# A change to a kernel

A Trainium2 kernel in raw Bass for eight cores. Each change is traced through the code before it is run; then its result is given, and at the end why.

## The inputs

From the reference program:

~~~python
kernel_name = 'mk_seq_postln_d1_jaxref_1024_6d45a6'
def setup_inputs(seed: int = 0):
    np.random.seed(seed)
    _w = jnp.asarray
    def _L0_attn_setup():
        import jax, jax.numpy as jnp
        import numpy as np
        B, S, D = (4, 2048, 1024)
        key = jax.random.key(seed)
        k1, k2 = jax.random.split(key)
        x = jax.random.normal(k1, (B, S, D), dtype=jnp.float32)
        W = jax.random.normal(k2, (2 * D, D), dtype=jnp.float32) * 0.02
        return {'x': x, 'W': W}
    _L0_attn_in = _L0_attn_setup()
    def _L0_ffn_setup():
        import jax, jax.numpy as jnp
        import numpy as np
        D_IN, D_HID = (1024, 4096)
        def _ternary(key, shape):
            return jax.random.randint(key, shape, -1, 2).astype(jnp.float32)
        def _tlin(x, w, s):
            return jnp.einsum('bsi,oi->bso', x, w) * s
        key = jax.random.key(seed)
        ks = jax.random.split(key, 12)
        inv = lambda fan: 1.0 / np.sqrt(fan).astype(np.float32)
        return {'x': jax.random.normal(ks[0], (4, 2048, D_IN), dtype=jnp.float32), 'w1_w': _ternary(ks[1], (D_HID, D_IN)), 'w1_s': jax.random.uniform(ks[2], (D_HID,), dtype=jnp.float32) * inv(D_IN), 'w2_w': _ternary(ks[3], (D_HID, D_IN)), 'w2_s': jax.random.uniform(ks[4], (D_HID,), dtype=jnp.float32) * inv(D_IN), 'h1_w': _ternary(ks[5], (D_HID, D_HID)), 'h1_s': jax.random.uniform(ks[6], (D_HID,), dtype=jnp.float32) * inv(D_HID), 'h2_w': _ternary(ks[7], (D_HID, D_HID)), 'h2_s': jax.random.uniform(ks[8], (D_HID,), dtype=jnp.float32) * inv(D_HID), 'w3_w': _ternary(ks[9], (D_IN, D_HID)), 'w3_s': jax.random.uniform(ks[10], (D_IN,), dtype=jnp.float32) * inv(D_HID)}
    _L0_ffn_in = _L0_ffn_setup()
    _d = {
        "L0_attn_x": _L0_attn_in["x"],
        "L0_attn_W": _L0_attn_in["W"],
        "L0_ffn_w1_w": _L0_ffn_in["w1_w"],
        "L0_ffn_w1_s": _L0_ffn_in["w1_s"],
        "L0_ffn_w2_w": _L0_ffn_in["w2_w"],
        "L0_ffn_w2_s": _L0_ffn_in["w2_s"],
        "L0_ffn_h1_w": _L0_ffn_in["h1_w"],
        "L0_ffn_h1_s": _L0_ffn_in["h1_s"],
        "L0_ffn_h2_w": _L0_ffn_in["h2_w"],
        "L0_ffn_h2_s": _L0_ffn_in["h2_s"],
        "L0_ffn_w3_w": _L0_ffn_in["w3_w"],
        "L0_ffn_w3_s": _L0_ffn_in["w3_s"],
    }
    _x0 = _d["L0_attn_x"]
    _d["L0_attn_x"] = jax.random.normal(jax.random.fold_in(jax.random.key(seed), 1), (2, 8192, 1024), dtype=_x0.dtype)
    del _x0
    return _d
~~~

## The kernel

This version passes the check below. Parts that the changes do not touch are left out, as marked.

~~~python
import ml_dtypes
import numpy as np
import concourse.bass as bass
import concourse.mybir as mybir
from concourse.bass_utils import run_bass_kernel_spmd
F32 = mybir.dt.float32
BF16 = mybir.dt.bfloat16
Act = mybir.ActivationFunctionType
Alu = mybir.AluOpType
AX = mybir.AxisListType
D = 1024
S = 8192
NSLOT = 16
NEG_BIG = -3.0e38
TAB_LNEXP = 6
TAB_SILU = 18
TAB_GELU = 10
KB1 = 1024
ITEMS = [[m for m in range(NSLOT) if m >= 2 * j] for j in range(8)]
PAIRS = [(j, m) for j, ms in enumerate(ITEMS) for m in ms]
NPAIR = len(PAIRS)
LAST_PAIR = [max(p for p in range(NPAIR) if PAIRS[p][0] == j) for j in range(8)]
FIRST = [j == 0 for j, m in PAIRS]
DIAG = [j == m // 2 for j, m in PAIRS]
HALVES = [1 if (DIAG[p] and PAIRS[p][1] % 2 == 0) else 2 for p in range(NPAIR)]
PREV = [max([q for q in range(p) if PAIRS[q][1] == PAIRS[p][1]], default=-1) for p in range(NPAIR)]
UPD = [sum(not f for f in FIRST[:p]) for p in range(NPAIR + 1)]
FIN = [sum(DIAG[:p]) for p in range(NPAIR + 1)]
FINAL_PAIR = [p for p in range(NPAIR) if DIAG[p]]
BLOCKS = [4 * h for h in HALVES]
BY_DMA = [n // 2 if p >= 4 and PAIRS[p][0] < 6 else 0 for p, n in enumerate(BLOCKS)]
NPB = 4
LAG = 3
PT_DMAS = [sum(BY_DMA[x] for x in range(p % NPB, p + 1, NPB)) for p in range(NPAIR)]
PIECES = ([("xq", 1, o, o + 2) for o in (0, 2, 4, 6)]
          + [("xq", q, o, o + 4) for q in (2, 3) for o in (0, 4)]
          + [(k, 2 * j + c, h) for j in range(8) for k in ("xt", "xk") for c in (0, 1) for h in (0, 1)]
          + [("wv", q) for q in range(4)])
NX = len(PIECES)
PIECES += [x for t in range(2) for x in (
    [("up", t, c) for c in range(32)]
    + [("h", t, g, i, q) for g in range(2) for i in range(16) for q in range(4)]
    + [("dn", t, oh, ch) for oh in range(2) for ch in range(8)])]
AT = {x: n for n, x in enumerate(PIECES)}
NLD = 8
NRAW = 3
KEPT = [x[0] == "dn" and x[2] == 1 and x[3] >= 4 for x in PIECES]
RING = [n for n in range(NX, len(PIECES)) if not KEPT[n]]
RING_AT = {n: k for k, n in enumerate(RING)}
DOWN_MM = 8 * 12 + 8
NEGM_C, ALPHA_C, RS_C = 0, NPAIR, 2 * NPAIR
NMT_C = 3 * NPAIR
L_C = NMT_C + 4
LINV_C = L_C + 16
BN_C = LINV_C + 16
MV_C = BN_C + 12 * 8
LNV_C = MV_C + 2 * 16
RSTD_C = LNV_C + 16
NB_C = RSTD_C + 16
EPS_C = NB_C + 16
ST_COLS = (EPS_C + 2 + 7) // 8 * 8
M5, M4, M3, M2, M1, M7, M6 = range(7)
W_FORM = [("add", 2), ("raw", 1), ("raw", 2), ("add", 0), ("add", 1), ("sub", 1), ("sub", 0)]
PLACE = [(0, 1, 2, 3), (0, 4, 5, 3)]
A12, A11, A22, A21 = range(4)
A_FORM = [("raw", A22), ("sub", 1), ("sub", 0), ("raw", A11), ("add", 1), ("add", 2), ("add", 0)]
PLAIN = (16, 48)
PLAIN_TILES = [((2, A12), (3, A22)), ((0, A11), (1, A21)), ((2, A11), (3, A21)), ((0, A12), (1, A22))]
def products(r):
    return 4 if r in PLAIN else 7
def forms_before(r):
    return r - sum(1 for x in PLAIN if x < r)
def piece_count(w):
    r, q = divmod(w, 4)
    return 4 * sum(products(x) for x in range(r)) + (q + 1) * products(r)
UP7 = tuple(range(3, 30, 2))
def seven_before(g):
    t, c = divmod(g, 32)
    return t * len(UP7) + sum(1 for x in UP7 if x < c)
def up_count(g):
    return 2 * g + 5 * seven_before(g)
def gates(g):
    return g + seven_before(g)
UP_BASE = [0]
for _c in range(31):
    UP_BASE.append(UP_BASE[-1] + (8 if _c in UP7 else 4))
UP_BEFORE = {}
# ... lines 88 to 93 left out
SUB_AT = [max(2 * i + 1, 10 + i) if i < 15 else 31 for i in range(16)]
FORMS_AT = {61: 0, 62: 1, 64: 2, 65: 3}
SCL_O = 0
ST_O = 512
IDB_O = ST_O + 4 * ST_COLS
RQ_O = IDB_O + 256
A_O = RQ_O + 32 * KB1
B_O = A_O + 64 * KB1
C_O = B_O + 64 * KB1
W_O = C_O + 16 * KB1
SUM_O = W_O + 4 * KB1 * NRAW
TMP_O = SUM_O + 10 * KB1
END_O = TMP_O + 6 * KB1
class KB:
    def __init__(self):
        nc = bass.Bass("TRN2", target_bir_lowering=False)
        self.nc = nc
        def din(name, shape, dtype=F32):
            return nc.dram_tensor(name, shape, dtype, kind="ExternalInput").ap()
# ... lines 113 to 125 left out
        self.outd = nc.dram_tensor("out", [NSLOT, 128, 1024], F32, kind="ExternalOutput").ap()
        self.d_x1r = nc.dram_tensor("x1rows", [128, NSLOT, 1024], BF16, kind="Internal").ap()
        self.ps = nc.alloc_psum_tensor("ps", [128, 4096], F32).ap()
        self.pst = []
        for b in range(4, 8):
            nc.psum_base = b
            self.pst.append(nc.alloc_psum_tensor(f"pst{b}", [128, 1024], BF16).ap())
        arena = nc.alloc_sbuf_tensor("arena", [128, END_O], mybir.dt.uint8)
        base = nc.lookup_mloc(arena).addr
        def at(name, off, shape, dtype):
            return nc.alloc_sbuf_tensor_at(name, shape, dtype, offset=base + off).ap()
# ... lines 137 to 160 left out
        self.z = at("z", RQ_O, [128, 8, 1024], F32)
        self.psb = [at(f"psb{i}", (C_O + 2 * i * KB1) if i < 3 else SUM_O, [128, 1024], BF16) for i in range(NPB)]
        self.ptb = [at(f"ptb{i}", (C_O + 6 * KB1 if i < 2 else SUM_O - 2 * KB1) + 2 * i * KB1, [128, 1024], BF16)
                    for i in range(NPB)]
        self.dm = at("dm", C_O + 10 * KB1, [128, 512], BF16)
        self.idf = at("idf", C_O + 11 * KB1, [128, 128], F32)
# ... lines 167 to 177 left out
        names = (
            "small eps first0 first1 first2 first3 first4 first5 first6 first7 first_v first_a cast_id ld0 ld1 ld2 ld3 ld4 ld5 ld6 ld7 q_mm q_ev_a q_ev_v "
            "s_mm t_mm o_mm rmax negm alpha expd pt_ev pt_dma0 pt_dma1 pt_dma2 pt_dma3 acc lsum linv norm "
            "xq_ld0 xq_ld1 f_t f_pt f_mm f_y f_bn f_mv f_lnv f_rstd f_nb f_x1 xt_mm xt_ev rows_st late x1_ld "
            "up_mm ucopied ucomb usum xform silu gate fadd0 fsub0 fadd1 fsub1 wsum h_mm copied comb gelu dn_mm z_mul z_add z_bn z_mv z_lnv z_rstd z_nb z_last z_out store").split()
        self.s = {n: nc.alloc_semaphore(name=n) for n in names}
    def load_table(self, e, idx):
        e.add_instruction(mybir.InstLoadActFuncSet(
            name=self.nc.get_next_instruction_name(), act_func_set_id=idx, ins=[], outs=[]))
    def col(self, c, n=1):
        return self.st[:, c:c + n]
    def piece(self, x):
        k = x[0]
        if k == "xq":
            return self.d_xq[x[1], x[2] // 4][:, x[2] % 4:x[2] % 4 + x[3] - x[2], :]
        if k == "wv":
            return self.d_wv[x[1]].rearrange("p a f -> p (a f)")
        if k == "xt":
            return self.d_xt[x[1], x[2]].rearrange("p a f -> p (a f)")
        if k == "xk":
            return self.d_xk[x[1], x[2]].rearrange("p a f -> p (a f)")
        if k == "up":
            return self.d_up[x[2]].rearrange("p b k f -> p (b k f)")
        if k == "h":
            return self.d_h[x[2]][x[3], x[4]].rearrange("p b k f -> p (b k f)")
        return self.d_dn[x[2], x[3]].rearrange("p a f -> p (a f)")
    def wait_cast(self, e, x):
        n = AT[x]
        e.wait_ge(self.s[f"ld{n % NLD}"], 16 * (n // NLD + 1))
    def weights(self, x):
        n = AT[x]
        return self.wl[x[3] - 4] if KEPT[n] else self.wb[RING_AT[n] % NRAW]
    def wait_weight_used(self, e, x):
        s = self.s
        if x[0] == "up":
            e.wait_ge(s["up_mm"], up_count(32 * x[1] + x[2] + 1))
        elif x[0] == "h":
            e.wait_ge(s["h_mm"], piece_count(128 * x[1] + 64 * x[2] + 4 * x[3] + x[4]))
        else:
            e.wait_ge(s["dn_mm"], DOWN_MM * x[1] + 8 * (8 * x[2] + x[3] + 1))
    def sync_program(self, e):
        s = self.s
        for o in range(8):
            if o >= 3:
                e.wait_ge(s[f"first{o - 3}"], 32)
            e.dma_start(out=self.xqf[o][:], in_=self.d_xq[0, o // 4][:, o % 4, :]).then_inc(s[f"first{o}"], 16)
            e.dma_start(out=self.wkf[o][:], in_=self.d_wk[o // 2][:, o % 2, :]).then_inc(s[f"first{o}"], 16)
        for p in range(NPAIR):
            if not BY_DMA[p]:
                continue
            e.wait_ge(s["expd"], p + 1)
            if p >= NPB:
                e.wait_ge(s["o_mm"], p - NPB + 1)
            for q in range(BLOCKS[p] - BY_DMA[p], BLOCKS[p]):
                e.dma_start(out=self.ptb[p % NPB][:, q * 128:(q + 1) * 128],
                            in_=self.psb[p % NPB][:, q * 128:(q + 1) * 128],
                            transpose=True).then_inc(s[f"pt_dma{p % NPB}"], 16)
        for m in range(NSLOT):
            e.wait_ge(s["f_x1"], m + 1)
            e.dma_start(out=self.d_x1r[:, m, :], in_=self.x1[:, m, :]).then_inc(s["rows_st"], 16)
        e.wait_ge(s["rows_st"], 16 * NSLOT)
        for t in range(2):
            e.wait_ge(s["h_mm"], piece_count(128 * t + 127))
            e.dma_start(out=self.x1r[:], in_=self.d_x1r[:, 8 * t:8 * t + 8, :]).then_inc(s["late"], 16)
            e.dma_start(out=self.s3[:], in_=self.d_s3).then_inc(s["late"], 16)
            if t == 0:
                for m in range(8):
                    for dd in range(8):
                        e.dma_start(out=self.x1fm[:, dd, m * 128:(m + 1) * 128],
                                    in_=self.d_x1r[:, 8 + m, dd * 128:(dd + 1) * 128],
                                    transpose=True).then_inc(s["x1_ld"], 16)
            for q in range(8):
                if q < 7:
                    e.wait_ge(s["z_out"], 7 * t + q + 1)
                else:
                    e.wait_ge(s["z_last"], t + 1)
                e.dma_start(out=self.outd[8 * t + q], in_=self.z[:, q, :]).then_inc(s["store"], 16)
        e.wait_ge(s["store"], 16 * NSLOT)
    def gpsimd_program(self, e):
        s = self.s
        for n, x in enumerate(PIECES):
            src = self.piece(x)
            if n >= NLD:
                e.wait_ge(s[f"ld{n % NLD}"], 16 * (n // NLD))
            k = x[0]
            if k == "xq":
                dst = self.xqb[:, x[1], x[2]:x[3], :]
                if n == 0:
                    e.wait_ge(s["first5"], 32)
            elif k == "xt":
                dst = self.rxt[x[1] % 4][:, 4 * x[2]:4 * x[2] + 4, :]
                src = src.rearrange("p (a f) -> p a f", a=4)
                if x == ("xt", 1, 0):
                    e.wait_ge(s["first_v"], 16)
                    e.wait_ge(s["first_a"], 8)
                if x[1] >= 4:
                    e.wait_ge(s["s_mm"], LAST_PAIR[x[1] // 2 - 2] + 1)
            elif k == "xk":
                dst = self.rxk[x[1] % 4][:, 2 * x[2]:2 * x[2] + 2, :]
                src = src.rearrange("p (a f) -> p a f", a=2)
                if x[1] >= 4:
                    e.wait_ge(s["o_mm"], LAST_PAIR[x[1] // 2 - 2] + 1)
            elif k == "wv":
                e.wait_ge(s["norm"], 4)
                dst = self.wvb[:, 2 * x[1]:2 * x[1] + 2, :]
                src = src.rearrange("p (a f) -> p a f", a=2)
            else:
                dst = self.weights(x)[:]
                if KEPT[n]:
                    e.wait_ge(s["h_mm"], piece_count(128 * x[1] + 127))
                elif RING_AT[n] >= NRAW:
                    self.wait_weight_used(e, PIECES[RING[RING_AT[n] - NRAW]])
            e.dma_start(out=dst, in_=src).then_inc(s[f"ld{n % NLD}"], 16)
    def first_differences(self, e, t, i):
        s = self.s
        e.wait_ge(s["gate"], gates(32 * t + 2 * i + 2))
        if t == 0:
            e.wait_ge(s["rows_st"], 16 * NSLOT)
        else:
            e.wait_ge(s["store"], 16 * 8)
        e.tensor_sub(out=self.fsub[:, :, i, :], in0=self.hid[:, 0:2, i, :], in1=self.hid[:, 2:4, i, :]
                     ).then_inc(s["fsub0"], 1)
    def wait_second_forms(self, e, t, i):
        s = self.s
        e.wait_ge(s["h_mm"], piece_count(128 * t + 60 + i // 4))
        e.wait_ge(s["gelu"], 4 * (32 * t + i + 1))
    def second_differences(self, e, t, i):
        s = self.s
        place = PLACE[1]
        self.wait_second_forms(e, t, i)
        e.tensor_sub(out=self.fsub[:, 0, i, :], in0=self.hid[:, place[A12], i, :], in1=self.hid[:, place[A22], i, :]
                     ).then_inc(s["fsub1"], 1)
        e.tensor_sub(out=self.fsub[:, 1, i, :], in0=self.hid[:, place[A11], i, :], in1=self.hid[:, place[A21], i, :]
                     ).then_inc(s["fsub1"], 1)
    def scores(self, e, p):
        s, ps = self.s, self.ps
        j, m = PAIRS[p]
        b0 = 2 * (p % 2)
        if p == 0:
            e.wait_ge(s["q_ev_a"], 16)
            e.wait_ge(s["q_ev_v"], 16)
            e.wait_ge(s["cast_id"], 1)
        if p >= 2:
            e.wait_ge(s["expd"], p - 1)
        for h in range(HALVES[p]):
            self.wait_cast(e, ("xt", 2 * j + h, 1))
            masked = DIAG[p] and h == HALVES[p] - 1
            for dk in range(8):
                i = e.matmul(ps[:, (b0 + h) * 512:(b0 + h + 1) * 512], self.qp[:, m, dk, :],
                             self.rxt[(2 * j + h) % 4][:, dk, :], start=(dk == 0), stop=(dk == 7 and not masked))
            if masked:
                i = e.matmul(ps[:, (b0 + h) * 512:(b0 + h + 1) * 512], self.idb[:], self.dm[:],
                             start=False, stop=True)
        i.then_inc(s["s_mm"], 1)
    def transposes(self, e, p):
        s = self.s
        e.wait_ge(s["expd"], p + 1)
        if p >= 2:
            e.wait_ge(s["pt_ev"], p - 1)
        for q in range(BLOCKS[p] - BY_DMA[p]):
            i = e.transpose(self.pst[2 + p % 2][:, q * 128:(q + 1) * 128],
                            self.psb[p % NPB][:, q * 128:(q + 1) * 128], self.idb[:])
        i.then_inc(s["t_mm"], 1)
    def values(self, e, p):
        s, ps = self.s, self.ps
        j, m = PAIRS[p]
        e.wait_ge(s["pt_ev"], p + 1)
        if p >= 1:
            e.wait_ge(s["acc"], p)
        nk = 4 * HALVES[p]
        for h in range(HALVES[p]):
            self.wait_cast(e, ("xk", 2 * j + h, 1))
        for oh in range(2):
            for k in range(nk):
                if oh == 0 and k == nk - BY_DMA[p]:
                    e.wait_ge(s[f"pt_dma{p % NPB}"], 16 * PT_DMAS[p])
                i = e.matmul(ps[:, (4 + oh) * 512:(5 + oh) * 512], self.ptb[p % NPB][:, k * 128:(k + 1) * 128],
                             self.rxk[(2 * j + k // 4) % 4][:, k % 4, oh * 512:(oh + 1) * 512],
                             start=(k == 0), stop=(k == nk - 1))
        i.then_inc(s["o_mm"], 1)
    def x1_transposes(self, e, m):
        s = self.s
        e.wait_ge(s["f_x1"], m + 1)
        if m >= 2:
            e.wait_ge(s["xt_ev"], m - 1)
        for dd in range(8):
            i = e.transpose(self.pst[m % 2][:, dd * 128:(dd + 1) * 128],
                            self.x1[:, m, dd * 128:(dd + 1) * 128], self.idb[:])
        i.then_inc(s["xt_mm"], 1)
    def px_transposes(self, e, m):
        s = self.s
        e.wait_ge(s["norm"], m + 1)
        if m >= 2:
            e.wait_ge(s["f_pt"], m - 1)
        for dd in range(8):
            i = e.transpose(self.pst[2 + m % 2][:, dd * 128:(dd + 1) * 128],
                            self.px[:, m, dd * 128:(dd + 1) * 128], self.idb[:])
        i.then_inc(s["f_t"], 1)
    def tensor_program(self, e):
        s, ps = self.s, self.ps
        for qc in range(2):
            for o in range(8):
                if qc == 0:
                    e.wait_ge(s["first_v"], 2 * o + 2)
                    e.wait_ge(s["first_a"], o + 1)
                else:
                    self.wait_cast(e, ("xq", 1, o // 2 * 2, o // 2 * 2 + 2))
                for i in range(8):
                    if qc == 1 and o == 0:
                        e.wait_ge(s["q_ev_v" if i % 2 else "q_ev_a"], i // 2 + 1)
                    x = e.matmul(ps[:, i * 512:(i + 1) * 512], self.wkb[:, o, i * 128:(i + 1) * 128],
                                 self.xqb[:, qc, o, :], start=(o == 0), stop=(o == 7))
                    if o == 7:
                        x.then_inc(s["q_mm"], 1)
        for qc in range(2, 4):
            self.wait_cast(e, ("xq", qc, 0, 4))
            self.wait_cast(e, ("xq", qc, 4, 8))
            for i in range(8):
                e.wait_ge(s["q_ev_v" if i % 2 else "q_ev_a"], 4 * (qc - 1) + i // 2 + 1)
                for o in range(8):
                    x = e.matmul(ps[:, i * 512:(i + 1) * 512], self.wkb[:, o, i * 128:(i + 1) * 128],
                                 self.xqb[:, qc, o, :], start=(o == 0), stop=(o == 7))
                x.then_inc(s["q_mm"], 1)
        for k in range(NPAIR + LAG):
            if k < NPAIR:
                self.scores(e, k)
            if 1 <= k <= NPAIR:
                self.transposes(e, k - 1)
            if k == NPAIR + LAG - 1:
                e.wait_ge(s["pt_ev"], NPAIR - 1)
                self.px_transposes(e, 0)
            if k >= LAG:
                self.values(e, k - LAG)
        e.wait_ge(s["pt_ev"], NPAIR)
        for m in range(NSLOT):
            if m + 1 < NSLOT:
                self.px_transposes(e, m + 1)
            e.wait_ge(s["f_pt"], m + 1)
            if m == 0:
                self.wait_cast(e, ("wv", 3))
                e.wait_ge(s["expd"], NPAIR)
            if m >= 2:
                e.wait_ge(s["f_y"], m - 1)
            for oh in range(2):
                b = 2 * (m % 2) + oh
                for dd in range(8):
                    i = e.matmul(ps[:, b * 512:(b + 1) * 512], self.pxt[m % 2][:, dd, :],
                                 self.wvb[:, dd, oh * 512:(oh + 1) * 512], start=(dd == 0), stop=(dd == 7))
            i.then_inc(s["f_mm"], 1)
            if 4 <= m < 12:
                if m == 4:
                    e.wait_ge(s["acc"], NPAIR)
                self.x1_transposes(e, m - 4)
        for t in range(2):
            for c in range(32):
                g = 32 * t + c
                self.wait_cast(e, ("up", t, c))
                if c == 0 and t == 0:
                    e.wait_ge(s["xt_ev"], 8)
                    e.wait_ge(s["f_y"], NSLOT)
                elif c == 0:
                    e.wait_ge(s["x1_ld"], 16 * 64)
                    e.wait_ge(s["z_mul"], 12)
                elif c == 1 and t == 0:
                    e.wait_ge(s["f_pt"], 16)
                elif c == 1:
                    e.wait_ge(s["z_mul"], 16)
                self.up_products(e, t, c)
            for g in range(2):
                for i in range(16):
                    for q in range(4):
                        self.seven_products(e, t, g, i, q)
            for oh in range(2):
                for ch in range(8 if oh == 0 else 4):
                    self.wait_cast(e, ("dn", t, oh, ch))
                    if oh == 0:
                        e.wait_ge(s["gelu"], 4 * (32 * t + 16 + 2 * ch + 2))
                    for tc in range(8):
                        if ch == 0 and oh == 0:
                            self.wait_bank(e, 7 * 32 * (t + 1) + tc)
                        elif ch == 0:
                            e.wait_ge(s["z_mul"], 16 * t + tc + 1)
                        self.last_products(e, t, oh, ch, tc).then_inc(s["dn_mm"], 1)
            for tc in range(8):
                for ch in range(4, 8):
                    if tc == 0:
                        self.wait_cast(e, ("dn", t, 1, ch))
                    x = self.last_products(e, t, 1, ch, tc)
                x.then_inc(s["dn_mm"], 1)
    def last_products(self, e, t, oh, ch, tc):
        wt = self.weights(("dn", t, oh, ch)).rearrange("p (a f) -> p a f", a=4)
        for dl in range(4):
            h = self.hid[:, 2 * (dl % 2) + tc // 4, 2 * ch + dl // 2, :]
            x = e.matmul(self.ps[:, tc * 512:(tc + 1) * 512], h[:, (tc % 4) * 128:(tc % 4 + 1) * 128], wt[:, dl, :],
                         start=(ch == 0 and dl == 0), stop=(ch == 7 and dl == 3))
        return x
    def up_bank(self, c, j):
        b = (UP_BASE[c] + j) % 8
        return self.ps[:, b * 512:(b + 1) * 512]
    def wait_up_bank(self, e, t, c, j):
        s = self.s
        before = UP_BEFORE[c, j]
        if before is None:
            return
        x, i = before
        g = 32 * t + x
        f = seven_before(g)
# ... lines 485 to 539 left out
    def seven_products(self, e, t, g, i, q):
        s, ps = self.s, self.ps
        hp = 128 * t + 64 * g + 4 * i + q
        raw = self.weights(("h", t, g, i, q)).rearrange("p (b k f) -> p b k f", b=4, k=4)
        r = 32 * t + 16 * g + i
        self.wait_cast(e, ("h", t, g, i, q))
        if i == 0 and g == 1:
            e.wait_ge(s["gelu"], 4 * (32 * t + 4 * q + 4))
        if r in PLAIN:
            self.plain_products(e, r, q, raw, PLACE[g])
            return
        e.wait_ge(s["wsum"], 2 * (4 * forms_before(r) + q + 1))
        if i == 0 and g == 0:
            e.wait_ge(s["gate"], gates(32 * t + 8 * q + 8))
            e.wait_ge(s["fadd0"], 16 * t + 4 * q + 4)
            e.wait_ge(s["fsub0"], 16 * t + 4 * q + 4)
        elif i <= 1 and g == 1:
            e.wait_ge(s["fadd1"], 3 * (16 * t + 4 * q + 4))
            e.wait_ge(s["fsub1"], 2 * (16 * t + 4 * q + 4))
        for j in range(7):
            n = 7 * (32 * t + 16 * g + i) + j
            if q == 0 and i == 0 and g == 0:
                e.wait_ge(s["silu"], gates(32 * (t + 1) - (1 if n % 8 < 4 else 0)))
                e.wait_ge(s["gate"], gates(32 * (t + 1) - (1 if n % 8 < 4 else 0)))
# ... lines 564 to 571 left out
            for k in range(4):
                x = e.matmul(ps[:, (n % 8) * 512:(n % 8 + 1) * 512], wf[:, wi, k, :], af[:, ai, 4 * q + k, :],
                             start=(q == 0 and k == 0), stop=(q == 3 and k == 3))
            x.then_inc(s["h_mm"], 1)
    def plain_products(self, e, r, q, raw, place):
        s = self.s
        for j in range(4):
            if q == 0:
                self.wait_bank(e, 7 * r + j)
            for b, (wi, ai) in enumerate(PLAIN_TILES[j]):
                for k in range(4):
                    x = e.matmul(self.bank(r, j), raw[:, wi, k, :], self.hid[:, place[ai], 4 * q + k, :],
                                 start=(q == 0 and k == 0 and b == 0), stop=(q == 3 and k == 3 and b == 1))
            x.then_inc(s["h_mm"], 1)
    def bank(self, r, j):
        b = (7 * r + j) % 8
        return self.ps[:, b * 512:(b + 1) * 512]
    def wait_product(self, e, r, j):
        e.wait_ge(self.s["h_mm"], piece_count(4 * r + 3) - products(r) + j + 1)
    def scale_result(self, e, t, oh, tc):
        s = self.s
        zz = self.z[:, tc, oh * 512:(oh + 1) * 512]
        e.wait_ge(s["dn_mm"], DOWN_MM * t + (56 if oh == 0 else 96) + tc + 1)
        e.tensor_mul(out=zz, in0=self.ps[:, tc * 512:(tc + 1) * 512],
                     in1=self.s3[:, oh * 512:(oh + 1) * 512]).then_inc(s["z_mul"], 1)
    def sum_result(self, e, t, oh, tc):
        s = self.s
        k = 16 * t + 8 * oh + tc
        zz = self.z[:, tc, oh * 512:(oh + 1) * 512]
        e.wait_ge(s["z_mul"], k + 1)
        e.tensor_add(out=zz, in0=zz, in1=self.x1r[:, tc, oh * 512:(oh + 1) * 512]).then_inc(s["z_add"], 1)
        e.wait_ge(s["z_add"], k + 1)
        e.bn_stats(out=self.col(BN_C + 12 * tc + 6 * oh, 6), in_=zz).then_inc(s["z_bn"], 1)
    def weight_sums(self, e, t, hp):
        s = self.s
        g, i, q = hp // 64, hp // 4 % 16, hp % 4
        raw = self.weights(("h", t, g, i, q)).rearrange("p (b k f) -> p b k f", b=4, k=4)
        self.wait_cast(e, ("h", t, g, i, q))
        if hp >= 2:
            before = hp - 2
            while (32 * t + before // 4) in PLAIN:
                before -= 2
            e.wait_ge(s["h_mm"], piece_count(128 * t + before))
        e.tensor_add(out=self.wadd[hp % 2][:], in0=raw[:, 0:3], in1=raw[:, 1:4]).then_inc(s["wsum"], 1)
        e.tensor_sub(out=self.wsub[hp % 2][:], in0=raw[:, 0:2], in1=raw[:, 2:4]).then_inc(s["wsum"], 1)
    def up_sums(self, e, t, c):
        s = self.s
        raw = self.weights(("up", t, c)).rearrange("p (b k f) -> p b k f", b=4, k=4)
        self.wait_cast(e, ("up", t, c))
        if c - 2 in UP7:
            e.wait_ge(s["up_mm"], up_count(32 * t + c - 1))
        e.tensor_add(out=self.wadd[0][:], in0=raw[:, 0:3], in1=raw[:, 1:4]).then_inc(s["usum"], 1)
        e.tensor_sub(out=self.wsub[0][:], in0=raw[:, 0:2], in1=raw[:, 2:4]).then_inc(s["usum"], 1)
    def x1_forms(self, e, t):
# ... lines 626 to 638 left out
        for k in range(4):
            if k == 3 and t == 1:
                e.wait_ge(s["store"], 16 * 8)
            e.tensor_sub(out=self.xsub2[k], in0=x11[:, k], in1=x21[:, k]).then_inc(s["xform"], 1)
    def wait_up(self, e, g, j):
        e.wait_ge(self.s["up_mm"], up_count(g) + j + 1)
# ... lines 645 to 702 left out
    def first_sums(self, e, t, i):
        s = self.s
        e.wait_ge(s["gate"], gates(32 * t + 2 * i + 2))
        e.tensor_add(out=self.fadd[:, :, i, :], in0=self.hid[:, 0:3, i, :], in1=self.hid[:, 1:4, i, :]
                     ).then_inc(s["fadd0"], 1)
    def second_sums(self, e, t, i):
        s = self.s
        self.wait_second_forms(e, t, i)
        for k, (u, v) in enumerate(((A12, A11), (A11, A22), (A22, A21))):
            e.tensor_add(out=self.fadd[:, k, i, :], in0=self.hid[:, PLACE[1][u], i, :],
                         in1=self.hid[:, PLACE[1][v], i, :]).then_inc(s["fadd1"], 1)
    def vector_program(self, e):
        s, ps = self.s, self.ps
        e.memset(self.eps4, 2.5e-6).then_inc(s["eps"], 1)
        e.memset(self.eps1, 1.0e-5).then_inc(s["eps"], 1)
        for o in range(8):
            e.wait_ge(s[f"first{o}"], 32)
            e.tensor_copy(out=self.xqb[:, 0, o, :], in_=self.xqf[o][:]).then_inc(s["first_v"], 1)
            e.tensor_copy(out=self.wkb[:, o, 0:512], in_=self.wkf[o][:, 0:512]).then_inc(s["first_v"], 1)
        for qc in range(4):
            if qc == 2:
                e.wait_ge(s["small"], 16 * 3)
                e.tensor_copy(out=self.idb[:], in_=self.idf[:]).then_inc(s["cast_id"], 1)
            for i in (1, 3, 5, 7):
                e.wait_ge(s["q_mm"], qc * 8 + i + 1)
                e.tensor_copy(out=self.qp[:, 4 * qc:4 * qc + 4, i, :],
                              in_=ps[:, i * 512:(i + 1) * 512].rearrange("p (a f) -> p a f", a=4)
                              ).then_inc(s["q_ev_v"], 1)
        for k in range(NPAIR + LAG):
            if k < NPAIR:
                j, m = PAIRS[k]
                w = 512 * HALVES[k]
                b0 = 2 * (k % 2)
                src = ps[:, b0 * 512:b0 * 512 + w]
                e.wait_ge(s["s_mm"], k + 1)
                if FIRST[k]:
                    e.reduce_max(out=self.col(NEGM_C + k), in_=src, axis=AX.X, negate=True).then_inc(s["negm"], 1)
                else:
                    nmt = self.col(NMT_C + k % 4)
                    e.reduce_max(out=nmt, in_=src, axis=AX.X, negate=True).then_inc(s["rmax"], 1)
                    e.wait_ge(s["rmax"], UPD[k] + 1)
                    e.tensor_scalar(out=self.col(NEGM_C + k), in0=nmt, scalar1=self.col(NEGM_C + PREV[k]),
                                    scalar2=None, op0=Alu.min).then_inc(s["negm"], 1)
            if k >= LAG:
                p = k - LAG
                j, m = PAIRS[p]
                src = ps[:, 4 * 512:6 * 512]
                e.wait_ge(s["o_mm"], p + 1)
                e.wait_ge(s["expd"], p + 1)
                if FIRST[p]:
                    e.tensor_copy(out=self.oacc[:, m, :], in_=src).then_inc(s["acc"], 1)
                else:
                    al = self.col(ALPHA_C + p)
                    e.wait_ge(s["acc"], PREV[p] + 1)
                    e.scalar_tensor_tensor(out=self.oacc[:, m, :], in0=self.oacc[:, m, :], scalar=al, in1=src,
                                           op0=Alu.mult, op1=Alu.add).then_inc(s["acc"], 1)
                    lp = self.col(L_C + m) if not FIRST[PREV[p]] else self.col(RS_C + PREV[p])
                    if UPD[p] >= 1:
                        e.wait_ge(s["lsum"], UPD[p])
                    e.scalar_tensor_tensor(out=self.col(L_C + m), in0=lp, scalar=al, in1=self.col(RS_C + p),
                                           op0=Alu.mult, op1=Alu.add).then_inc(s["lsum"], 1)
                if DIAG[p]:
                    lf = self.col(L_C + m) if not FIRST[p] else self.col(RS_C + p)
                    if not FIRST[p]:
                        e.wait_ge(s["lsum"], UPD[p + 1])
                    e.reciprocal(out=self.col(LINV_C + m), in_=lf).then_inc(s["linv"], 1)
        for m in range(NSLOT + 1):
            if m < NSLOT:
                b = 2 * (m % 2)
                y = self.y[m % 3]
                e.wait_ge(s["f_mm"], m + 1)
                e.wait_ge(s[f"xq_ld{m % 2}"], 16 * (m // 2 + 1))
                if m >= 3:
                    e.wait_ge(s["f_x1"], m - 2)
                e.scalar_tensor_tensor(out=y[:], in0=ps[:, b * 512:(b + 2) * 512], scalar=0.5, in1=self.xqt[m % 2][:],
                                       op0=Alu.mult, op1=Alu.add).then_inc(s["f_y"], 1)
                bn = BN_C + 12 * (m % 2)
                e.wait_ge(s["f_y"], m + 1)
                e.bn_stats(out=self.col(bn, 6), in_=y[:, 0:512]).then_inc(s["f_bn"], 1)
                e.bn_stats(out=self.col(bn + 6, 6), in_=y[:, 512:1024]).then_inc(s["f_bn"], 1)
                e.wait_ge(s["f_bn"], 2 * m + 2)
                e.bn_aggr(out=self.col(MV_C + 2 * m, 2), in_=self.col(bn, 12)).then_inc(s["f_mv"], 1)
            if m >= 1:
                q = m - 1
                e.wait_ge(s["f_rstd"], q + 1)
                e.scalar_tensor_tensor(out=self.col(NB_C + q), in0=self.col(MV_C + 2 * q), scalar=-1.0,
                                       in1=self.col(RSTD_C + q), op0=Alu.mult, op1=Alu.mult).then_inc(s["f_nb"], 1)
        for t in range(2):
            for c in range(32):
                g = 32 * t + c
                if c == 31:
                    e.wait_ge(s["up_mm"], up_count(32 * t + max(UP7) + 1))
                    self.weight_sums(e, t, 0)
                if c == 0 and t == 0:
                    e.wait_ge(s["f_x1"], NSLOT)
                    e.wait_ge(s["f_pt"], NSLOT)
# ... lines 799 to 802 left out
                else:
# ... lines 804 to 806 left out
                    e.scalar_tensor_tensor(out=self.hid[:, 2 * (c % 2):2 * (c % 2) + 2, c // 2, :],
                                           in0=ps[:, b * 512:(b + 2) * 512].rearrange("p (h f) -> p h f", h=2),
                                           scalar=self.scl[:, 1, c:c + 1],
                                           in1=self.s1t.rearrange("p (h f) -> p h f", h=2),
                                           op0=Alu.mult, op1=Alu.mult).then_inc(s["gate"], 1)
                if c == 0:
                    self.x1_forms(e, t)
                    self.up_sums(e, t, min(UP7))
                if c in UP7 and c + 2 in UP7:
                    self.up_sums(e, t, c + 2)
                if c % 2 == 1:
# ... lines 818 to 821 left out
            for hp in range(128):
                r = 32 * t + hp // 4
                if hp == 0:
                    e.wait_ge(s["gate"], gates(32 * (t + 1)))
                if hp + 1 < 128 and 32 * t + (hp + 1) // 4 not in PLAIN:
                    self.weight_sums(e, t, hp + 1)
                if hp % 4 == 3 and r not in PLAIN:
                    self.combine(e, t, r)
                if hp in FORMS_AT:
# ... lines 831 to 852 left out
    def normalise(self, e, m):
        s = self.s
        p = FINAL_PAIR[m]
        e.wait_ge(s["linv"], m + 1)
        e.wait_ge(s["acc"], p + 1)
        e.wait_ge(s["s_mm"], p + 1)
        e.activation(out=self.px[:, m, :], in_=self.oacc[:, m, :], func=Act.Copy,
                     scale=self.col(LINV_C + m)).then_inc(s["norm"], 1)
    def px_copy(self, e, q):
        s = self.s
        e.wait_ge(s["norm"], 10)
        e.wait_ge(s["f_t"], q + 1)
        if q >= 2:
            e.wait_ge(s["f_mm"], q - 1)
        e.copy(out=self.pxt[q % 2].rearrange("p a f -> p (a f)"), in_=self.pst[2 + q % 2][:]).then_inc(s["f_pt"], 1)
    def load_rows(self, e, m):
        s = self.s
        if m < 2:
            e.wait_ge(s["norm"], 9 + m)
        else:
            e.wait_ge(s["f_y"], m - 1)
        e.dma_start(out=self.xqt[m % 2][:], in_=self.d_xqtok[m]).then_inc(s[f"xq_ld{m % 2}"], 16)
    def rstd_of_rows(self, e, m):
        s = self.s
        e.wait_ge(s["f_mv"], m + 1)
        e.activation(out=self.col(LNV_C + m), in_=self.col(MV_C + 2 * m + 1), func=Act.Ln,
                     bias=self.eps4).then_inc(s["f_lnv"], 1)
        e.wait_ge(s["f_lnv"], m + 1)
        e.activation(out=self.col(RSTD_C + m), in_=self.col(LNV_C + m), func=Act.Exp,
                     scale=-0.5).then_inc(s["f_rstd"], 1)
    def scalar_program(self, e):
        s, ps = self.s, self.ps
        self.load_table(e, TAB_LNEXP)
        for o in range(8):
            e.wait_ge(s[f"first{o}"], 32)
            e.copy(out=self.wkb[:, o, 512:1024], in_=self.wkf[o][:, 512:1024]).then_inc(s["first_a"], 1)
        e.dma_start(out=self.idf[:], in_=self.d_id).then_inc(s["small"], 16)
        e.dma_start(out=self.dm[:], in_=self.d_dm).then_inc(s["small"], 16)
        e.dma_start(out=self.scl[:], in_=self.d_scl).then_inc(s["small"], 16)
        for qc in range(4):
            for i in (0, 2, 4, 6):
                e.wait_ge(s["q_mm"], qc * 8 + i + 1)
                e.copy(out=self.qp[:, 4 * qc:4 * qc + 4, i, :],
                       in_=ps[:, i * 512:(i + 1) * 512].rearrange("p (a f) -> p a f", a=4)).then_inc(s["q_ev_a"], 1)
        for k in range(NPAIR + LAG + 1):
            if 1 <= k <= NPAIR:
                p = k - 1
                w = 128 * (BLOCKS[p] - BY_DMA[p])
                e.wait_ge(s["t_mm"], p + 1)
                if p >= NPB:
                    e.wait_ge(s["o_mm"], p - NPB + 1)
                e.copy(out=self.ptb[p % NPB][:, 0:w], in_=self.pst[2 + p % 2][:, 0:w]).then_inc(s["pt_ev"], 1)
            if k < NPAIR:
                w = 512 * HALVES[k]
                b0 = 2 * (k % 2)
                e.wait_ge(s["negm"], k + 1)
                if not FIRST[k]:
                    e.activation(out=self.col(ALPHA_C + k), in_=self.col(NEGM_C + PREV[k]), func=Act.Exp,
                                 scale=-1.0, bias=self.col(NEGM_C + k)).then_inc(s["alpha"], 1)
                if k >= NPB:
                    e.wait_ge(s["t_mm"], k - NPB + 1)
                    if BY_DMA[k - NPB]:
                        e.wait_ge(s[f"pt_dma{k % NPB}"], 16 * PT_DMAS[k - NPB])
                e.activation(out=self.psb[k % NPB][:, 0:w], in_=ps[:, b0 * 512:b0 * 512 + w], func=Act.Exp,
                             bias=self.col(NEGM_C + k), accum_out=self.col(RS_C + k)).then_inc(s["expd"], 1)
            if k == NPAIR + LAG - 2:
                self.load_rows(e, 0)
                self.load_rows(e, 1)
            if k == NPAIR + LAG - 1:
                self.px_copy(e, 0)
            if k > LAG and DIAG[k - LAG - 1]:
                self.normalise(e, PAIRS[k - LAG - 1][1])
        e.wait_ge(s["eps"], 2)
        for m in range(NSLOT + 2):
            if m + 1 < NSLOT:
                self.px_copy(e, m + 1)
            if 1 <= m <= NSLOT:
                self.rstd_of_rows(e, m - 1)
                if m + 1 < NSLOT:
                    self.load_rows(e, m + 1)
            if m >= 2:
                q = m - 2
                e.wait_ge(s["f_nb"], q + 1)
                e.activation(out=self.x1[:, q, :], in_=self.y[q % 3][:], func=Act.Identity,
                             scale=self.col(RSTD_C + q), bias=self.col(NB_C + q)).then_inc(s["f_x1"], 1)
            if 4 <= m < 12:
                self.x1_copy(e, m - 4)
        self.load_table(e, TAB_SILU)
        for t in range(2):
            for c in range(32):
                g = 32 * t + c
                b = 4 * (c % 2)
                self.silu(e, t, c)
            self.load_table(e, TAB_GELU)
            for g in range(2):
                for i in range(16):
                    self.hidden_rows(e, t, g, i)
            self.load_table(e, TAB_LNEXP)
            for q in range(8):
                e.wait_ge(s["z_mv"], 8 * t + q + 1)
                e.activation(out=self.col(LNV_C + q), in_=self.col(MV_C + 2 * q + 1), func=Act.Ln, bias=self.eps1
                             ).then_inc(s["z_lnv"], 1)
                e.wait_ge(s["z_lnv"], 8 * t + q + 1)
                e.activation(out=self.col(RSTD_C + q), in_=self.col(LNV_C + q), func=Act.Exp,
                             scale=-0.5).then_inc(s["z_rstd"], 1)
                if q >= 1:
                    zz = self.z[:, q - 1, :]
                    e.wait_ge(s["z_nb"], 7 * t + q)
                    e.activation(out=zz, in_=zz, func=Act.Identity, scale=self.col(RSTD_C + q - 1),
                                 bias=self.col(NB_C + q - 1)).then_inc(s["z_out"], 1)
            if t == 0:
                self.load_table(e, TAB_SILU)
    def hidden_rows(self, e, t, g, i):
# ... lines 966 to 970 left out
        def gelu(tile, block, after):
            if after:
                e.wait_ge(s["comb"], 8 * f + after)
            row = 2 * i + (1 if block in (A21, A22) else 0)
            e.activation(out=self.hid[:, place[block], i, :], in_=tile, func=Act.Gelu,
                         scale=self.scl[:, 2 + g, row:row + 1]).then_inc(s["gelu"], 1)
        if r in PLAIN:
            e.wait_ge(s["fadd1"], 3 * (16 * t + 1))
            e.wait_ge(s["fsub1"], 2 * (16 * t + 1))
            for j, block in enumerate((A12, A21, A11, A22)):
                self.wait_product(e, r, j)
                gelu(self.bank(r, j), block, 0)
            return
        if i == 0 and g == 0:
            e.wait_ge(s["gate"], gates(32 * (t + 1)))
        if r >= 1:
# ... lines 987 to 997 left out
    def silu(self, e, t, c):
        s, ps = self.s, self.ps
        g = 32 * t + c
        s1 = self.scl[:, 0, c:c + 1]
        if g >= 1:
            e.wait_ge(s["gate"], gates(g))
        if c not in UP7:
            b = UP_BASE[c] % 8
            e.wait_ge(s["up_mm"], up_count(g) + 1)
            e.activation(out=self.s1t[:], in_=ps[:, b * 512:(b + 2) * 512], func=Act.Silu, scale=s1
                         ).then_inc(s["silu"], 1)
            return
# ... lines 1010 to 1020 left out
    def x1_copy(self, e, m):
        s = self.s
        e.wait_ge(s["xt_mm"], m + 1)
        e.copy(out=self.x1fm[:, :, m * 128:(m + 1) * 128],
               in_=self.pst[m % 2].rearrange("p (a f) -> p a f", a=8)).then_inc(s["xt_ev"], 1)
# ... lines 1026 to 1028 left out
            def _(e):
                self.sync_program(e)
            @block.gpsimd
            def _(e):
                self.gpsimd_program(e)
            @block.tensor
            def _(e):
                self.tensor_program(e)
            @block.vector
            def _(e):
                self.vector_program(e)
            @block.scalar
            def _(e):
                self.scalar_program(e)
        return self.nc
def _rows(c):
    return ((4 * np.arange(16) + c)[:, None] * 128 + np.arange(128)[None, :]).reshape(-1)
def _stage_inputs(inp):
    f32 = np.float32
    def arr(name):
        return np.ascontiguousarray(np.asarray(inp[name]), dtype=f32)
    def lay(a, shape, perm):
        return np.ascontiguousarray(a.reshape(shape).transpose(perm))
    x = arr("L0_attn_x")
    W = arr("L0_attn_W")
# ... lines 1054 to 1085 left out
_NC_CACHE = {}
def _get_nc():
    if "nc" not in _NC_CACHE:
        _NC_CACHE["nc"] = KB().build()
    return _NC_CACHE["nc"]
def kernel(**inputs):
    nc = _get_nc()
    in_maps = _stage_inputs(inputs)
    res = run_bass_kernel_spmd(nc, in_maps, core_ids=list(range(8)))
    out = np.zeros((2, S, D), dtype=np.float32)
    for core in range(8):
        b, c = divmod(core, 4)
        out[b, _rows(c)] = res.results[core]["out"].reshape(2048, 1024)
    return out
~~~

## The check

Each version is built for the chip and then run in the instruction-level simulator with its race detector on. The run must end, and the outputs must be finite and agree with the reference within bounds. A version can fail by a data race, a semaphore race, a deadlock, NaN or inf, wrong values, a read of memory that it has not written, or a refusal by the build. The simulator fills memory that was never written with NaN and refuses most reads of bytes that still belong to an earlier tile.

## Change 1, to the kernel above

~~~diff
--- before.py
+++ after.py
@@ -28,9 +28,12 @@
 FIN = [sum(DIAG[:p]) for p in range(NPAIR + 1)]
 FINAL_PAIR = [p for p in range(NPAIR) if DIAG[p]]
 BLOCKS = [4 * h for h in HALVES]
-BY_DMA = [n // 2 if p >= 4 and PAIRS[p][0] < 6 else 0 for p, n in enumerate(BLOCKS)]
+BY_SP = [n // 2 if p >= 4 and PAIRS[p][0] < 6 else 0 for p, n in enumerate(BLOCKS)]
+BY_ACT = [n // 2 for n in BY_SP]
+BY_DMA = [a + b for a, b in zip(BY_SP, BY_ACT)]
 NPB = 4
 LAG = 3
+O_BANK = [{NPAIR - 3: 0, NPAIR - 2: 2}.get(p, 4) for p in range(NPAIR)]
 PT_DMAS = [sum(BY_DMA[x] for x in range(p % NPB, p + 1, NPB)) for p in range(NPAIR)]
 PIECES = ([("xq", 1, o, o + 2) for o in (0, 2, 4, 6)]
           + [("xq", q, o, o + 4) for q in (2, 3) for o in (0, 4)]
@@ -228,7 +231,7 @@
             e.wait_ge(s["expd"], p + 1)
             if p >= NPB:
                 e.wait_ge(s["o_mm"], p - NPB + 1)
-            for q in range(BLOCKS[p] - BY_DMA[p], BLOCKS[p]):
+            for q in range(BLOCKS[p] - BY_SP[p], BLOCKS[p]):
                 e.dma_start(out=self.ptb[p % NPB][:, q * 128:(q + 1) * 128],
                             in_=self.psb[p % NPB][:, q * 128:(q + 1) * 128],
                             transpose=True).then_inc(s[f"pt_dma{p % NPB}"], 16)
@@ -342,8 +345,13 @@
         s, ps = self.s, self.ps
         j, m = PAIRS[p]
         e.wait_ge(s["pt_ev"], p + 1)
-        if p >= 1:
-            e.wait_ge(s["acc"], p)
+        if O_BANK[p] == 4:
+            before = max([x for x in range(p) if O_BANK[x] == 4], default=-1)
+            if before >= 0:
+                e.wait_ge(s["acc"], before + 1)
+        else:
+            e.wait_ge(s["expd"], p + 2)
+            e.wait_ge(s["negm"], p + 2)
         nk = 4 * HALVES[p]
         for h in range(HALVES[p]):
             self.wait_cast(e, ("xk", 2 * j + h, 1))
@@ -351,7 +359,7 @@
             for k in range(nk):
                 if oh == 0 and k == nk - BY_DMA[p]:
                     e.wait_ge(s[f"pt_dma{p % NPB}"], 16 * PT_DMAS[p])
-                i = e.matmul(ps[:, (4 + oh) * 512:(5 + oh) * 512], self.ptb[p % NPB][:, k * 128:(k + 1) * 128],
+                i = e.matmul(ps[:, (O_BANK[p] + oh) * 512:(O_BANK[p] + oh + 1) * 512], self.ptb[p % NPB][:, k * 128:(k + 1) * 128],
                              self.rxk[(2 * j + k // 4) % 4][:, k % 4, oh * 512:(oh + 1) * 512],
                              start=(k == 0), stop=(k == nk - 1))
         i.then_inc(s["o_mm"], 1)
@@ -746,7 +754,7 @@
             if k >= LAG:
                 p = k - LAG
                 j, m = PAIRS[p]
-                src = ps[:, 4 * 512:6 * 512]
+                src = ps[:, O_BANK[p] * 512:(O_BANK[p] + 2) * 512]
                 e.wait_ge(s["o_mm"], p + 1)
                 e.wait_ge(s["expd"], p + 1)
                 if FIRST[p]:
@@ -915,6 +923,14 @@
                         e.wait_ge(s[f"pt_dma{k % NPB}"], 16 * PT_DMAS[k - NPB])
                 e.activation(out=self.psb[k % NPB][:, 0:w], in_=ps[:, b0 * 512:b0 * 512 + w], func=Act.Exp,
                              bias=self.col(NEGM_C + k), accum_out=self.col(RS_C + k)).then_inc(s["expd"], 1)
+                if BY_ACT[k]:
+                    e.wait_ge(s["expd"], k + 1)
+                    if k >= NPB:
+                        e.wait_ge(s["o_mm"], k - NPB + 1)
+                    for q in range(BLOCKS[k] - BY_DMA[k], BLOCKS[k] - BY_SP[k]):
+                        e.dma_start(out=self.ptb[k % NPB][:, q * 128:(q + 1) * 128],
+                                    in_=self.psb[k % NPB][:, q * 128:(q + 1) * 128],
+                                    transpose=True).then_inc(s[f"pt_dma{k % NPB}"], 16)
             if k == NPAIR + LAG - 2:
                 self.load_rows(e, 0)
                 self.load_rows(e, 1)
~~~

### Trace

1. Hunks in order.
   - Constants: `BY_DMA` becomes `BY_SP + BY_ACT`. `O_BANK` sends pair `NPAIR - 3` to bank 0, pair `NPAIR - 2` to bank 2, and the rest to bank 4.
   - `sync_program`: SP transposes the last `BY_SP[p]` blocks of `psb` into `ptb`, counted on `pt_dma{p % 4}`.
   - `values`: the `acc` wait is rewritten per bank pair, with `expd` and `negm` waits for the two moved pairs. The matmul output address uses `O_BANK[p]`.
   - `vector_program`: the accumulate source uses `O_BANK[p]`.
   - `scalar_program`: ACT issues `BY_ACT[k]` DMA transposes after the exp, on the same `pt_dma`.

2. Numbers. The lengths of `ITEMS` are 16, 14, 12, 10, 8, 6, 4, 2, so `NPAIR = 72`. Pairs 66 to 69 are j=6 with m=12..15. Pairs 70 and 71 are j=7 with m=14, 15. Thus `O_BANK[69] = 0` and `O_BANK[70] = 2`. For 8 blocks, `BY_SP` is 4, `BY_ACT` 2 and `BY_DMA` 6. For 4 blocks they are 2, 1 and 3. They are zero for p < 4 and p >= 66.

3. Are all blocks covered once? With 8 blocks, PE transposes blocks 0..1 and ACT copies `w = 256` columns. The ACT DMA covers `range(2, 4)` and the SP DMA `range(4, 8)`. With 4 blocks the split is 0, then 1, then 2..3. `values` waits for `pt_dma` at `k == nk - BY_DMA[p]`, which is 2 or 1. Coverage is exact and disjoint.

4. Can the shared `pt_dma` be met by the wrong increments? `PT_DMAS` sums both queues' DMAs in the slot, and each wait asks for 16 times the full sum. The next use of the slot is p+4. SP and ACT both wait there for `o_mm >= p + 1`, and the matmuls of `values(p)` stand behind the wait on `pt_dma`. No later increment can enter before the earlier total is reached.

5. Is `psb` or `ptb` reused too soon? The exp for k waits for `t_mm >= k - 3` and, when `BY_DMA[k - NPB]` is nonzero, for the full `pt_dma` of k-4. The ACT DMA waits for `expd >= k + 1`, its own exp's completion, and for `o_mm >= k - 3`. Those cover the source and the destination.

6. Can ACT block itself at `o_mm >= k - 3`? It needs `values(k - 4)`, in tensor iteration k-1. That needs `pt_ev` k-3 (ACT iteration k-3), `acc` from vector iteration k-2, and `pt_dma` of k-4, already issued. The preceding `transposes(k - 2)` needs `expd >= k - 1`, from ACT iteration k-2. For k=10 every item belongs to ACT iterations below 10. No cycle arises here.

7. Two streams now transpose: SP and ACT are both given transposes of pair p once `expd >= p + 1`. The Trainium skill's DMA page states that transposes from SP and from ACT in flight together can silently corrupt both destinations, and that the later stream must wait for the earlier one's full count. No printed line makes one wait for the other within a pair. This is a real hazard on the chip. Whether the simulator reports it cannot be told from the lines. Automatic serialization cannot be assumed in raw code.

8. Values of pair 69 into banks 0 and 1. The last scores there are pair 70's (`b0 = 0`). `values(69)` waits for `expd >= 71` and `negm >= 71`, so both readers of pair 70 are done. Pair 71's scores go to banks 2 and 3. Entry is ordered.

9. Values of pair 70 into banks 2 and 3. It waits for `expd >= 72` and `negm >= 72`, closing pair 71's exp and max. Pair 71 itself goes to bank 4, where `before = 68`, and waits for `acc >= 69`, which frees banks 4 and 5. The waits at 72 are reachable: pair 71's scores need only `expd >= 70` and are issued in tensor iteration 71, before `values(70)` in iteration 73.

10. Who writes banks 0 and 1 next, after the accumulate of pair 69 reads them? That read is `src = ps[:, O_BANK[p] * 512:...]` in vector iteration 72, and it raises `acc` to 70. The next writer is the projection, m=0, with `b = 2 * (m % 2) + oh`, banks 0 and 1. Its waits are `pt_ev >= 72`, `norm >= 2` (from `px_transposes(1)`), `f_pt >= 1`, the `wv` load and `expd >= 72`. None names `acc >= 70`.

11. Does one of them imply it indirectly?
    - The preceding `values(71)` waits only for `acc >= 69`, which is pair 68.
    - `f_pt >= 1` comes from `px_copy(0)` at ACT k=74, placed before that iteration's `normalise`. It waits for `norm >= 10` and `f_t >= 1`.
    - Earlier on ACT: k=73 considers pair 69 (m=15, not diagonal) and k=72 pair 68 (m=14, not diagonal). At k=71 pair 67 (j=6, m=13) is diagonal and waits for `acc >= 68`. So `px_copy(0)` implies 68.
    - The `wv` pieces wait for `norm >= 4`; the last `xk` before them waits for `o_mm >= 66`.
    - `expd` and `pt_ev` at 72 come from ACT's iterations 71 and 72 and depend on no later `acc`.

    So nothing orders the vector read of banks 0 and 1 before the PE write into them. Before the change, `expd >= 72` was enough because banks 0 to 3 held only scores; the accumulator used banks 4 and 5.

12. Is the pair 70 result exposed too? Its reader raises `acc` to 71, and the next writer of banks 2 and 3 is m=1, behind `f_pt >= 2`. `px_copy(1)` follows on ACT the `normalise` of pair 70 at k=74 (j=7, m=14, diagonal), which waits for `acc >= 71`. That one closes.

13. Could duration hide step 11? Between `values(69)` and m=0, PE runs 8 matmuls for pair 70 and 16 for pair 71, which often gives VectorE time. That is timing, not a semaphore; a race detector judges ordering. The PSUM page also makes a TensorE write against a VectorE read in one bank and quadrant a collision.

14. Weighing. Coverage, counts and progress hold. The transposing streams are met earlier in time but may not be modelled; if reported as a conflict they would point the same way. The unordered pair in step 11 exists on every schedule: vector `scalar_tensor_tensor` of pair 69 against the m=0 projection matmuls in banks 0 and 1. The forecast is a data race.

Verdict before the run: it fails with a data race (chance of passing: 7 in 100).

### Result

The version failed with a data race.

~~~text
RaceCondition: Serialization hazard (transpose DMA then transpose DMA): the earlier instruction completes at semaphore $132 >= 16 and engine Activation has only waited for $132 >= 0 when the current instruction issues; two descriptor streams (different issuing engines or SWDGE queues) may have crossbar transposes in flight at the same time. On trn2 both complete with status ok while whole source rows can land in the wrong columns of both destinations. Make that engine wait for the value the earlier instruction completes at, its full completion count: a smaller count, or waiting only until the earlier instruction has issued, is not enough.
Earlier instruction:
I-148 :  SP DmaTransposeAnt out=[dt.bfloat16@ptb0_94_set+512:[[1024, 128], [1, 128]]] in=[dt.bfloat16@psb0_90_set+512:[[1024, 128], [1, 128]]] tile_src_rows=16 tile_src_cols=128  update:S[pt_dma0]+=16
Current instruction:
I-22487 : ACT DmaTransposeAnt out=[dt.bfloat16@ptb0_94_set+256:[[1024, 128], [1, 128]]] in=[dt.bfloat16@psb0_90_set+256:[[1024, 128], [1, 128]]] tile_src_rows=16 tile_src_cols=128  update:S[pt_dma0]+=16
~~~

## Trying a fix

Step 7 found this: I-148 on SP and I-22487 on ACT transpose pair 4 from slot 0, and ACT has waited only for $132 (`pt_dma0`) >= 0, not 16. Both queues need full-count waits in both directions. Step 11's missing `acc >= 70` is mended too.

~~~diff
--- before.py
+++ after.py
@@ -236,4 +236,5 @@
                             in_=self.psb[p % NPB][:, q * 128:(q + 1) * 128],
                             transpose=True).then_inc(s[f"pt_dma{p % NPB}"], 16)
+            e.wait_ge(s[f"pt_dma{p % NPB}"], 16 * PT_DMAS[p])
         for m in range(NSLOT):
             e.wait_ge(s["f_x1"], m + 1)
@@ -424,4 +425,5 @@
             if m == 0:
                 self.wait_cast(e, ("wv", 3))
+                e.wait_ge(s["acc"], NPAIR - 2)
                 e.wait_ge(s["expd"], NPAIR)
             if m >= 2:
@@ -928,4 +930,5 @@
                     if k >= NPB:
                         e.wait_ge(s["o_mm"], k - NPB + 1)
+                    e.wait_ge(s[f"pt_dma{k % NPB}"], 16 * (PT_DMAS[k] - BY_ACT[k]))
                     for q in range(BLOCKS[k] - BY_DMA[k], BLOCKS[k] - BY_SP[k]):
                         e.dma_start(out=self.ptb[k % NPB][:, q * 128:(q + 1) * 128],
~~~

ACT starts after SP's share of a pair has landed, and SP starts the next pair, or the later `x1fm` transposes, after ACT's share has landed. Slot reuse through `o_mm` keeps the partial counts unambiguous. The added waits could form a cycle, but each names transfers already able to issue. `acc >= 70` orders pair 69's read before the projection. A fault in left-out lines remains the main risk. Chance of passing: 85 in 100.

The patched version passed the check.

The run confirms that the build, the race detector and the values accept the patched version, which was not run on a chip. Two-way full-count waits cure the transpose fault and keep both queues. They give up overlap between the SP and ACT transposes, and ACT is held before later work until SP's share lands. The `acc` wait was not tested alone, so the need for it is not proven by a run.

## Why change 1 failed

The Trainium skill's DMA page gives the rule: crossbar transposes of two issuing engines must not be in flight together, and the later stream must wait for the earlier one's full completion count. Before the change ACT issued no DMA transposes in this loop, so SP's was the only transposing stream. The hazard is real on the chip: source rows can land in wrong columns of both destinations, with status ok.

The trace in hindsight. The class was right, but the verdict rested on another pair: step 11's projection matmuls against the accumulate of pair 69. Step 7 had the reported cause but left its reporting open; the message settles that.

Step 9's "need only `expd >= 70`" is false: `scores` also calls `wait_cast` for the `xt` pieces.

Step 11 recounts correctly: the waits before m = 0 imply at most `acc >= 69` (from `values(71)`; `px_copy(0)` gives only 68), and 70 is needed. No message reports it, and no run kept that gap with the transposes mended. The patched version closes it with `acc >= NPAIR - 2`, which is 70, at m = 0. For m = 1 step 12's order suffices.

To carry over. When a change issues DMA transposes from a second engine, check that the later stream waits for the earlier stream's full completion count before its first transpose, even where the blocks are disjoint. Where the two streams alternate, check it at every handover, in both directions.
